# A change to a kernel

A Trainium2 kernel in Tile for eight cores. Each change is traced through the code before it is run; then its result is given, and at the end why.

## The inputs

From the reference program:

~~~python
kernel_name = 'mk_xattn_ffn_d1_seqx_r2_80f759'
_drawn_inputs = setup_float32
def setup_float32(seed: int=0):
    np.random.seed(seed)
    _w = jnp.asarray
    def _rec_inputs():
        import jax
        import jax.numpy as jnp
        _rk = jax.random.key(0)
        x = -0.000125 + 0.9999 * jax.random.normal(jax.random.fold_in(_rk, 1), (8, 100, 512), jnp.float32)
        _lenS = 100 - jax.random.randint(jax.random.fold_in(_rk, 7), (8,), 0, max(1, 100 // 4) + 1, jnp.int32)
        _lenS2 = 722 - jax.random.randint(jax.random.fold_in(_rk, 8), (8,), 0, max(1, 722 // 4) + 1, jnp.int32)
        _ctx_1024P = jax.random.normal(jax.random.fold_in(_rk, 11), (8, 16, 512), jnp.float32)
        _ctx_1024c = jax.random.dirichlet(jax.random.fold_in(_rk, 511), 0.3 * jnp.ones((16,), jnp.float32), (8, 722))
        _ctx_1024t = jnp.einsum('bsk,bkd->bsd', _ctx_1024c, _ctx_1024P)
        _ctx_1024t = _ctx_1024t * jax.lax.rsqrt(jnp.mean(jnp.square(_ctx_1024t)) + 1e-12) * 0.953939
        ctx_1024 = -1.78809e-06 + 0.0312453 * (_ctx_1024t + 0.3 * jax.random.normal(jax.random.fold_in(_rk, 611), (8, 722, 512), jnp.float32))
        return (x, ctx_1024)
    x, ctx_1024 = _rec_inputs()
    def _L0_xattn_setup():
        import jax, jax.numpy as jnp
        import numpy as np
        E, T, H, F = (16, 1024, 512, 2048)
        key = jax.random.key(0)
        kx, k1, k2, k3 = jax.random.split(key, 4)
        s = 1.0 / np.sqrt(H)
        return {'x': jax.random.normal(kx, (E, T, H), dtype=jnp.float32), 'w1': jax.random.normal(k1, (E, F, H), dtype=jnp.float32) * s, 'v1': jax.random.normal(k2, (E, F, H), dtype=jnp.float32) * s, 'w2': jax.random.normal(k3, (E, F, H), dtype=jnp.float32) * s}
    _L0_xattn_all = _L0_xattn_setup()
    _L0_xattn_in = {k: v for k, v in _L0_xattn_all.items() if k in ()}
    del _L0_xattn_all
    def _L0_ffn_setup():
        import jax, jax.numpy as jnp
        import numpy as np
        B, S, D, F, E = (2, 1024, 512, 1024, 16)
        key = jax.random.key(0)
        k = jax.random.split(key, 4)
        scale1 = float(np.sqrt(2.0 / D))
        scale2 = float(np.sqrt(2.0 / F))
        return {'h': jax.random.normal(k[0], (B, S, D), dtype=jnp.float32), 'router_w': jax.random.normal(k[1], (D, E), dtype=jnp.float32) * (1.0 / np.sqrt(D)), 'w1': jax.random.normal(k[2], (E, D, F), dtype=jnp.float32) * scale1, 'b1': jnp.zeros((E, F), dtype=jnp.float32), 'w2': jax.random.normal(k[3], (E, F, D), dtype=jnp.float32) * scale2, 'b2': jnp.zeros((E, D), dtype=jnp.float32)}
    _L0_ffn_all = _L0_ffn_setup()
    _L0_ffn_in = {k: v for k, v in _L0_ffn_all.items() if k in ('router_w', 'w1', 'b1', 'w2', 'b2')}
    del _L0_ffn_all
    return {'x': x, 'ctx_1024': ctx_1024, 'L0_ffn_router_w': _L0_ffn_in['router_w'], 'L0_ffn_w1': _L0_ffn_in['w1'], 'L0_ffn_b1': _L0_ffn_in['b1'], 'L0_ffn_w2': _L0_ffn_in['w2'], 'L0_ffn_b2': _L0_ffn_in['b2']}
def setup_float32(seed=0):
    import zlib
    import numpy as np
    out = dict(_drawn_inputs(seed))
    spreads = {'L0_ffn_b1': (0.0, 0.416), 'L0_ffn_b2': (0.0, 0.407)}
    factors = {}
    for name, (base, spread) in spreads.items():
        noise = np.random.default_rng([zlib.crc32(name.encode()), seed]).standard_normal(out[name].shape)
        drawn = base * np.exp(spread * noise) if base else spread * noise
        out[name] = jnp.asarray(drawn.astype(out[name].dtype))
    for name, factor in factors.items():
        out[name] = (out[name] * factor).astype(out[name].dtype)
    return out
def setup_inputs():
    return {k: jnp.asarray(v).astype(jnp.bfloat16) for k, v in setup_float32(0).items()}
~~~

## The kernel

This version passes the check below.

~~~python
import concourse.bass as bass
from concourse import mybir
BF = mybir.dt.bfloat16
F32 = mybir.dt.float32
U32 = mybir.dt.uint32
I32 = mybir.dt.int32
ACT = mybir.ActivationFunctionType
ALU = mybir.AluOpType
AX = mybir.AxisListType
ET = mybir.EngineType
G = [list(range(8))]
MESH = ("core_a", "core_b", "hbm")
T, D, S, E, F = 100, 512, 722, 16, 1024
NB = 8
CAP = 256
W = CAP - 2
XW = T + E + 1
def input_shard_spec():
    return {
        "x": (MESH, None, None),
        "ctx_1024": (MESH, None, None),
        "L0_ffn_w1": (MESH, None, None),
        "L0_ffn_b1": (MESH, None),
        "L0_ffn_w2": (MESH, None, None),
    }
def kernel(tc, ins, outs):
    nc = tc.nc
    x, ctx = ins["x"], ins["ctx_1024"]
    rw, w1, b1 = ins["L0_ffn_router_w"], ins["L0_ffn_w1"], ins["L0_ffn_b1"]
    w2, b2 = ins["L0_ffn_w2"], ins["L0_ffn_b2"]
    out = outs[0]
    SB = [min(128, S - 128 * j) for j in range(6)]
    PE, AC, DV = ET.PE, ET.Activation, ET.DVE
    with tc.sbuf_pool(name="sb", bufs=1) as pool, tc.psum_pool(name="ps", bufs=1) as psp, \
            tc.manual_schedule(engines={PE, AC, DV, ET.Pool}):
        def sb(shape, dt, name):
            return pool.tile(shape, dt, name=name)
        def ps(shape, dt, name, bank):
            return psp.tile(shape, dt, name=name, tag=f"b{bank}")
        x_sb = sb([T, D], BF, "x_sb")
        nc.sync.dma_start(out=x_sb[:], in_=x[0])
        xw = sb([128, 4, XW], BF, "xw")
        ctx_sb = sb([128, 6, D], BF, "ctx_sb")
        cf = ctx[0]
        nc.vector.memset(xw[:, :, T + E:], 1.0)
        nc.scalar.dma_start(out=ctx_sb[:, 0:2, :], in_=cf[0:256].rearrange("(q p) d -> p q d", p=128))
        nc.sync.dma_start(out=ctx_sb[:, 2:4, :], in_=cf[256:512].rearrange("(q p) d -> p q d", p=128))
        nc.scalar.dma_start(out=ctx_sb[:, 4, :], in_=cf[512:640])
        nc.sync.dma_start(out=ctx_sb[0:82, 5, :], in_=cf[640:722])
        nc.sync.dma_start(out=xw[:, :, T:T + E], in_=rw[:, :].rearrange("(k p) e -> p k e", p=128))
        w1_sb = sb([128, 2, 4, F], BF, "w1_sb")
        w2_sb = sb([128, 2, 8, D], BF, "w2_sb")
        b1_sb = sb([128, 2, F], BF, "b1_sb")
        b2_sb = sb([128, D], BF, "b2_sb")
        zero = sb([128, 512], BF, "zero")
        nc.vector.memset(zero[:], 0.0)
        ones = sb([128, CAP], BF, "ones")
        nc.vector.memset(ones[:], 1.0)
        ones32 = sb([T, 128], F32, "ones32")
        nc.vector.memset(ones32[:], 1.0)
        mhalf = sb([T, 1], F32, "mhalf")
        nc.vector.memset(mhalf[:], -0.5)
        qinc = sb([128, 2 * NB + 1], F32, "qinc")
        nc.vector.memset(qinc[:, 0:1], 1.0)
        qs = sb([128, NB], F32, "qs")
        nc.vector.memset(qs[:], 0.0)
        ohT = sb([128, T], BF, "ohT")
        nc.vector.memset(ohT[:], 0.0)
        nc.vector.memset(b2_sb[:], 0.0)
        ctxT = sb([128, 6, 4, 128], BF, "ctxT")
        nc.vector.memset(ctxT[:, 5, :, SB[5]:], 0.0)
        warm_in = sb([128, 1], F32, "warm_in")
        nc.vector.memset(warm_in[:], 0.0)
        dummy = sb([128, 1], F32, "dummy")
        nc.scalar.activation(out=dummy[:], in_=warm_in[:], func=ACT.Gelu_apprx_tanh)
        ident = sb([128, 128], BF, "ident")
        nc.gpsimd.affine_select(out=ident[:], in_=ones[:, :128], pattern=[[-1, 128]], compare_op=ALU.is_equal,
                                fill=0.0, base=0, channel_multiplier=1)
        tri = sb([T, T], BF, "tri")
        nc.gpsimd.affine_select(out=tri[:], in_=ones[:T, :T], pattern=[[1, T]], compare_op=ALU.is_gt,
                                fill=0.0, base=0, channel_multiplier=-1)
        iota_i = sb([128, CAP], I32, "iota_i")
        xall = [sb([128, NB, 256], BF, f"xall{i}") for i in range(2)]
        for i in range(2):
            nc.sync.dma_start(out=xall[i][96:].rearrange("p (a b) f -> p a (b f)", a=4), in_=zero[96:].unsqueeze(1).to_broadcast([32, 4, 512]))
        for e in range(2):
            for i in range(2):
                nc.sync.dma_start(out=w1_sb[:, e, :, i * 512:(i + 1) * 512],
                                  in_=w1[e, :, i * 512:(i + 1) * 512].rearrange("(k p) f -> p k f", p=128))
        iota0 = sb([T, E], F32, "iota0")
        iotab = sb([128, CAP], BF, "iotab")
        def pool_setup():
            nc.gpsimd.iota(iota_i[:], pattern=[[1, CAP]], base=0, channel_multiplier=0)
            nc.gpsimd.tensor_copy(iota0[:], iota_i[:T, :E])
            nc.gpsimd.tensor_scalar(out=iotab[:], in0=iota_i[:], scalar1=1.0, scalar2=None, op0=ALU.add)
            nc.gpsimd.memset(iotab[:, W:], -1.0)
        pool_setup()
        def ln_stats(srcs, name):
            st = sb([T, len(srcs), 6], F32, name + "_st")
            for i, src in enumerate(srcs):
                nc.vector.bn_stats(out=st[:, i], in_=src)
            mv = sb([T, 2], F32, name + "_mv")
            nc.vector.bn_aggr(out=mv[:], in_=st[:].rearrange("p a b -> p (a b)"))
            ve = sb([T, 1], F32, name + "_ve")
            nc.vector.tensor_scalar(out=ve[:], in0=mv[:, 1:2], scalar1=1e-5, scalar2=None, op0=ALU.add)
            rstd = sb([T, 1], F32, name + "_rstd")
            pw = nc.gpsimd.tensor_tensor(out=rstd[:], in0=ve[:], in1=mhalf[:], op=ALU.pow)
            nm = sb([T, 1], F32, name + "_nm")
            nc.vector.tensor_scalar(out=nm[:], in0=mv[:, 0:1], scalar1=-1.0, scalar2=None, op0=ALU.mult)
            return mv, rstd, nm, pw
        def warm(n, bank, cols=256):
            z = ps([128, cols], F32, "z", bank)
            for _ in range(n):
                nc.tensor.matmul(z[:], lhsT=zero[:, :128], rhs=zero[:, :cols], start=True, stop=True)
        warm(10, 7)
        xT_ps = ps([128, 4, T], BF, "xT_ps", 3)
        for k in range(4):
            nc.tensor.transpose(xT_ps[:, k], x_sb[:, k * 128:(k + 1) * 128], ident[:T, :T])
        nc.scalar.copy(xw[:, :, :T], xT_ps[:])
        mv1, rstd1, nm1, pw1 = ln_stats([x_sb[:]], "l1")
        with tc.issue_after(pw1.ins):
            nc.gpsimd.memset(b1_sb[:], 0.0)
        nc.sync.dma_start(out=b1_sb[0:1], in_=b1[:, :].rearrange("(o e) f -> o e f", o=1))
        dg = sb([T, 2, T], F32, "dg")
        nc.vector.tensor_scalar(out=dg[:, 0], in0=ident[:T, :T], scalar1=nm1[:], scalar2=None, op0=ALU.mult)
        mc = sb([128, 2 * T], F32, "mc")
        csn = sb([T, E], F32, "csn")
        x1_ps = [ps([128, 2, XW], F32, f"x1_ps{p}", (4, 5, 3)[p]) for p in range(2)]
        t32 = sb([128, 6, T], F32, "t32")
        g32 = sb([128, 6, T], F32, "g32")
        h = sb([128, 6, T], BF, "h")
        c32 = sb([128, 6, E + 1], F32, "c32")
        chl = sb([128, 6, 2, E + 1], BF, "chl")
        def ctx_t(j, copy):
            n = SB[j]
            tp = ps([128, 4, 128], BF, "tp", j % 3)
            for k in range(4):
                nc.tensor.transpose(tp[:, k, :n], ctx_sb[:n, j, k * 128:(k + 1) * 128], ident[:n, :n])
            copy(ctxT[:, j, :, :n], tp[:, :, :n])
        def mm1(j):
            for k in range(4):
                nc.tensor.matmul(x1_ps[j // 2][:, j % 2], lhsT=ctxT[:, j, k], rhs=xw[:, k], start=(k == 0), stop=(k == 3))
        def act1(p, eng):
            xp, s = x1_ps[p], slice(2 * p, 2 * p + 2)
            for i in range(2):
                nc.vector.scalar_tensor_tensor(out=t32[:, 2 * p + i], in0=mc[:, :T], scalar=xp[:, i, T + E:], in1=xp[:, i, :T],
                                               op0=ALU.mult, op1=ALU.add)
            mrb = mc[:, T:2 * T].unsqueeze(1).to_broadcast([128, 2, T])
            nc.vector.tensor_tensor(out=t32[:, s], in0=t32[:, s], in1=mrb, op=ALU.mult)
            nc.scalar.copy(c32[:, s], xp[:, :, T:])
            nc.scalar.copy(chl[:, s, 0], xp[:, :, T:])
            nc.scalar.activation(out=g32[:, s], in_=t32[:, s], func=ACT.Gelu_apprx_tanh)
            nc.gpsimd.tensor_tensor(out=chl[:, s, 1], in0=c32[:, s], in1=chl[:, s, 0], op=ALU.subtract)
            eng.tensor_tensor(out=h[:, s], in0=t32[:, s], in1=g32[:, s], op=ALU.mult)
        def mm2(p):
            for i in range(2):
                j, n = 2 * p + i, SB[2 * p + i]
                for l in range(2):
                    nc.tensor.matmul(lg_ps, lhsT=h[:n, j], rhs=chl[:n, j, l], start=False, stop=(j == 5 and l == 1))
                for a in range(2):
                    nc.tensor.matmul(x2_ps[a], lhsT=h[:n, j], rhs=ctx_sb[:n, j, a * 256:(a + 1) * 256], start=False, stop=(j == 5))
        vcopy, scopy = nc.vector.tensor_copy, nc.scalar.copy
        nc.vector.tensor_scalar(out=dg[:, 1], in0=ident[:T, :T], scalar1=rstd1[:], scalar2=None, op0=ALU.mult)
        ctx_t(0, scopy)
        ctx_t(1, vcopy)
        ctx_t(2, scopy)
        mc_ps = ps([128, 2 * T], F32, "mc_ps", 3)
        nc.tensor.matmul(mc_ps[:], lhsT=ones32[:], rhs=dg[:], start=True, stop=True)
        nc.vector.tensor_copy(mc[:], mc_ps[:])
        mm1(0)
        mm1(1)
        ctx_t(3, scopy)
        ctx_t(4, scopy)
        mm1(2)
        ctx_t(5, scopy)
        act1(0, nc.gpsimd)
        mm1(3)
        act1(1, nc.gpsimd)
        cs_ps = ps([T, E], F32, "cs_ps", 6)
        for k in range(4):
            nc.tensor.matmul(cs_ps[:], lhsT=ones[:, :T], rhs=xw[:, k, T:T + E], start=(k == 0), stop=(k == 3))
        x2a_ps = ps([T, 256], F32, "x2a_ps", 0)
        x2b_ps = ps([T, 256], F32, "x2b_ps", 7)
        x2_ps = (x2a_ps[:], x2b_ps[:])
        for a in range(2):
            nc.tensor.matmul(x2_ps[a], lhsT=ident[:T, :T], rhs=x_sb[:, a * 256:(a + 1) * 256], start=True, stop=False)
        x1_ps.append(ps([128, 2, XW], F32, "x1_ps2", 3))
        mm1(4)
        mm1(5)
        lg_ps = ps([T, E + 1], F32, "lg_ps", 4)[:]
        for k in range(4):
            nc.tensor.matmul(lg_ps, lhsT=xw[:, k, :T], rhs=xw[:, k, T:], start=(k == 0), stop=False)
        act1(2, nc.vector)
        nc.scalar.activation(out=dummy[:], in_=warm_in[:], func=ACT.Gelu)
        nc.vector.tensor_scalar(out=csn[:], in0=cs_ps[:], scalar1=-1.0 / D, scalar2=None, op0=ALU.mult)
        mm2(0)
        mm2(1)
        mm2(2)
        oall = sb([T, 2, NB], BF, "oall")
        with tc.collective(replica_groups=G, shared_outs=[oall[:], xall[0][:T], xall[1][:T]], sems=3, stream="o") as cc:
            nm2 = sb([T, 1], F32, "nm2")
            nc.vector.tensor_scalar(out=nm2[:], in0=lg_ps[:, E:], scalar1=-1.0 / D, scalar2=None, op0=ALU.mult)
            lg = sb([T, E], F32, "lg")
            nc.vector.scalar_tensor_tensor(out=lg[:], in0=csn[:], scalar=lg_ps[:, E:], in1=lg_ps[:, :E], op0=ALU.mult, op1=ALU.add)
            sq = sb([T, 256], BF, "sq")
            ss = sb([T, 2], F32, "ss")
            for a in range(2):
                nc.scalar.activation(out=sq[:], in_=x2_ps[a], func=ACT.Square, bias=nm2[:], accum_out=ss[:, a:a + 1])
            mx = sb([T, 8], F32, "mx")
            nc.vector.max(mx[:], lg[:])
            mi = sb([T, 8], U32, "mi")
            nc.vector.max_index(mi[:], mx[:], lg[:])
            mif = sb([T, 1], F32, "mif")
            nc.vector.tensor_copy(mif[:], mi[:, 0:1])
            oh = sb([T, E], BF, "oh")
            nc.vector.tensor_scalar(out=oh[:], in0=iota0[:], scalar1=mif[:], scalar2=None, op0=ALU.is_equal)
            var2 = sb([T, 1], F32, "var2")
            nc.vector.tensor_tensor(out=var2[:], in0=ss[:, 0:1], in1=ss[:, 1:2], op=ALU.add)
            nc.vector.tensor_scalar(out=var2[:], in0=var2[:], scalar1=1.0 / D, scalar2=1e-5, op0=ALU.mult, op1=ALU.add)
            incs = [cc.remote_dma_broadcast_einops(oall[:], oh[:].rearrange("p (s e) -> p s e", s=8), remote_sem=cc.sems[0],
                                                   rearrange="R p S e -> S p e R")]
            rstd2 = sb([T, 1], F32, "rstd2")
            nc.gpsimd.tensor_tensor(out=rstd2[:], in0=var2[:], in1=mhalf[:], op=ALU.pow)
            shift = sb([T, 1], F32, "shift")
            nc.vector.tensor_tensor(out=shift[:], in0=nm2[:], in1=rstd2[:], op=ALU.mult)
            xn2 = [sb([T, 256], BF, f"xn2{i}") for i in range(2)]
            nc.scalar.activation(out=xn2[0][:], in_=x2_ps[0], func=ACT.Identity, scale=rstd2[:], bias=shift[:])
            nc.vector.tensor_scalar(out=xn2[1][:], in0=x2_ps[1], scalar1=nm2[:], scalar2=rstd2[:],
                                    op0=ALU.add, op1=ALU.mult)
            for i in range(2):
                incs.append(cc.remote_dma_broadcast_einops(xall[i][:T], xn2[i][:], remote_sem=cc.sems[1 + i],
                                                           repeat="R p f -> S p R f"))
            for s, inc, dst in zip(cc.sems, incs, (oall[:], xall[0][:T], xall[1][:T])):
                cc.wait_inc(s, inc, acquire=[dst])
            sent = cc.last_trigger
        for i in range(2):
            for e in range(2):
                dma = nc.sync.dma_start(out=w2_sb[:, e, i * 4:(i + 1) * 4],
                                        in_=w2[e, i * 512:(i + 1) * 512].rearrange("(k p) f -> p k f", p=128))
                tc.add_manual_dep(dma.ins, sent.ins.name,
                                  mybir.DependencyInfo(mybir.DependencyClass.Sync, mybir.DependencyReason.DATA),
                                  reason="the tokens leave first")
        nc.sync.dma_start(out=b2_sb[0:E, :], in_=b2[:, :])
        pieces = ((0, 1), (2,), (3,))
        part = [sb([128, NB, len(p), T], BF, f"part{i}") for i, p in enumerate(pieces)]
        yr = [sb([128, NB, len(p), T], BF, f"yr{i}") for i, p in enumerate(pieces)]
        fall = [sb([T, NB, 256], BF, f"fall{i}") for i in range(2)]
        fin = [sb([T, 256], BF, f"fin{i}") for i in range(2)]
        with tc.collective(replica_groups=G, shared_outs=[t[:] for t in yr + fall], sems=5, stream="r") as cc:
            z = sb([T, 1], F32, "z")
            nc.vector.tensor_scalar(out=z[:], in0=mx[:, 0:1], scalar1=rstd2[:], scalar2=0.5, op0=ALU.mult, op1=ALU.mult)
            th = sb([T, 1], F32, "th")
            nc.scalar.activation(out=th[:], in_=z[:], func=ACT.Tanh)
            x2 = sb([T, D], F32, "x2")
            for a in range(2):
                nc.scalar.copy(x2[:, a * 256:(a + 1) * 256], x2_ps[a])
            gate = sb([T, 1], F32, "gate")
            nc.vector.tensor_scalar(out=gate[:], in0=th[:], scalar1=0.5, scalar2=0.5, op0=ALU.mult, op1=ALU.add)
            warm(9, 6, 512)
            oflat = oall[:].rearrange("p e b -> p (e b)")
            pc_ps = ps([128, 2, 2 * NB], F32, "pc_ps", 7)
            nc.tensor.matmul(pc_ps[:, 1], lhsT=ones[:T, :128], rhs=oflat, start=True, stop=True)
            nc.tensor.matmul(pc_ps[:T, 0], lhsT=tri[:], rhs=oflat, start=True, stop=True)
            ohT_ps = ps([E, T], BF, "ohT_ps", 6)
            nc.tensor.transpose(ohT_ps[:], oh[:], ident[:T, :T])
            nc.scalar.copy(ohT[:E], ohT_ps[:])
            bb_ps = ps([T, D], F32, "bb_ps", 5)
            nc.tensor.matmul(bb_ps[:], lhsT=ohT[:], rhs=b2_sb[:], start=True, stop=True)
            nc.vector.tensor_tensor_scan(out=qinc[:, 1:], data0=ones[:, :2 * NB], data1=pc_ps[:, 1], initial=1.0,
                                         op0=ALU.mult, op1=ALU.add)
            cn = sb([1, 3], F32, "cn")
            nc.gpsimd.tensor_scalar(out=cn[:, 0:2], in0=qinc[0:1, NB::NB], scalar1=-1.0, scalar2=float(W), op0=ALU.add, op1=ALU.min)
            nc.gpsimd.tensor_tensor(out=cn[:, 2:3], in0=cn[:, 1:2], in1=cn[:, 0:1], op=ALU.subtract)
            ci = sb([1, 4], I32, "ci")
            nc.gpsimd.tensor_scalar(out=ci[:, 0:3], in0=cn[:], scalar1=1.0, scalar2=None, op0=ALU.max)
            nc.gpsimd.tensor_copy(ci[:, 3:4], cn[:, 0:1])
            q = sb([T, 2 * NB], F32, "q")
            nc.vector.tensor_tensor(out=q[:], in0=pc_ps[:T, 0], in1=qinc[:T, :2 * NB], op=ALU.add)
            nc.vector.tensor_tensor(out=q[:], in0=q[:], in1=oflat, op=ALU.mult)
            nc.vector.tensor_tensor(out=qs[:T], in0=q[:, :NB], in1=q[:, NB:], op=ALU.add)
            P = sb([128, NB, CAP], BF, "P")
            for b in range(NB):
                nc.vector.tensor_scalar(out=P[:, b], in0=iotab[:], scalar1=qs[:, b:b + 1], scalar2=None, op0=ALU.is_equal)
            def widths(engine, et, *cols):
                return [nc.values_load(ci[0:1, c:c + 1], engines=[et], min_val=0, max_val=CAP,
                                       skip_runtime_bounds_check_because="clamped to the slots in use") for c in cols]
            aA, aB = widths(nc.scalar, AC, 0, 2)
            asr = [nc.scalar.shape_register(i) for i in range(4)]
            nc.scalar.move_shape(asr, [[(1, aA), (CAP, 2)], [(1, aA)], [(1, aB), (CAP, 2)], [(1, aA), (2 * CAP, 2)]])
            (off,) = widths(nc.vector, DV, 3)
            res = sb([T, D], F32, "res")
            nc.vector.scalar_tensor_tensor(out=res[:], in0=bb_ps[:], scalar=gate[:], in1=x2[:], op0=ALU.mult, op1=ALU.add)
            PT = sb([128, 2, NB, T], BF, "PT")
            def slots_to_tokens(m):
                pt = ps([128, NB, T], BF, "pt", m)
                for b in range(NB):
                    nc.tensor.transpose(pt[:, b], P[:T, b, m * 128:(m + 1) * 128], ident[:T, :T])
                nc.vector.tensor_copy(PT[:, m], pt[:])
            xs = [sb([128, 4, CAP], BF, f"xs{e}") for e in range(2)]
            gps = [ps([128, 2 * CAP], F32, f"gp{k}", (2, 3, 4, 7)[k]) for k in range(4)]
            for k in range(4):
                nc.tensor.matmul(gps[k][:], lhsT=zero[:, :128], rhs=zero[:], start=True, stop=True)
            nA, nAB, nB = widths(nc.tensor, PE, 0, 1, 2)
            sr = [nc.tensor.shape_register(i) for i in range(3)]
            nc.tensor.move_shape(sr, [[(1, nA)], [(1, nB)], [(1, nAB)]])
            for k in range(4):
                gp = gps[k]
                gd = gp[:, :CAP].shape_from_register(sr[2])
                for b in range(NB):
                    nc.tensor.matmul(gd, lhsT=xall[k // 2][:, b, (k % 2) * 128:(k % 2 + 1) * 128],
                                     rhs=P[:, b].shape_from_register(sr[2]), start=(b == 0), stop=(b == NB - 1))
                nc.scalar.activation(out=xs[0][:, k].shape_from_register(asr[1]), in_=gp[:, :CAP].shape_from_register(asr[1]), func=ACT.Copy)
                nc.vector.tensor_copy(xs[1][:, k], gp[:, bass.ds(off, CAP)])
            slots_to_tokens(0)
            slots_to_tokens(1)
            hT = [sb([128, 8, CAP], BF, f"hT{e}") for e in range(2)]
            for e in range(2):
                for c2 in range(4):
                    hp = ps([128, 2, CAP], F32, "hp", (5, 6, 0, 1)[c2])
                    for i in range(2):
                        c = 2 * c2 + i
                        hd = hp[:, i].shape_from_register(sr[e])
                        nc.tensor.matmul(hd, lhsT=b1_sb[:, e, c * 128:(c + 1) * 128],
                                         rhs=ones[:].shape_from_register(sr[e]), start=True, stop=False)
                        for k in range(4):
                            nc.tensor.matmul(hd, lhsT=w1_sb[:, e, k, c * 128:(c + 1) * 128],
                                             rhs=xs[e][:, k].shape_from_register(sr[e]), start=False, stop=(k == 3))
                    nc.scalar.activation(out=hT[e][:, 2 * c2:2 * c2 + 2].shape_from_register(asr[2 * e]),
                                         in_=hp[:].shape_from_register(asr[2 * e]), func=ACT.Gelu)
            ysb = sb([128, 2, 4, 128], BF, "ysb")
            yT = sb([128, 4, 2 * CAP], BF, "yT")
            def stage2(c):
                ya = ps([128, CAP], F32, "ya", (5, 6)[c % 2])
                yb = gps[c]
                for e, y in enumerate((ya, yb)):
                    yd = y[:, :CAP].shape_from_register(sr[e])
                    for k in range(8):
                        nc.tensor.matmul(yd, lhsT=w2_sb[:, e, k, c * 128:(c + 1) * 128],
                                         rhs=hT[e][:, k].shape_from_register(sr[e]), start=(k == 0), stop=(k == 7))
                nc.scalar.activation(out=yT[:, c, :CAP].shape_from_register(asr[1]), in_=ya[:].shape_from_register(asr[1]), func=ACT.Copy)
                nc.vector.tensor_copy(yT[:, c, bass.ds(off, CAP)], yb[:, :CAP])
            def y_rows(c):
                tp = ps([128, 2, 128], BF, "typ", c % 2)
                for m in range(2):
                    nc.tensor.transpose(tp[:, m], yT[:, c, m * 128:(m + 1) * 128], ident[:])
                scopy(ysb[:, :, c], tp[:])
            def ungather(c):
                i, j = (0, c) if c < 2 else (c - 1, 0)
                for g in range(2):
                    up = ps([128, 4, T], F32, "up", ((2, 3), (4, 5), (6, 2), (3, 4))[c][g])
                    for m in range(2):
                        nc.tensor.matmul(up[:], lhsT=ysb[:, m, c], rhs=PT[:, m, 4 * g:4 * g + 4], start=(m == 0), stop=(m == 1))
                    (vcopy if g else scopy)(part[i][:, 4 * g:4 * g + 4, j], up[:])
            stage2(0)
            stage2(1)
            y_rows(0)
            stage2(2)
            y_rows(1)
            ungather(0)
            stage2(3)
            y_rows(2)
            ungather(1)
            y_rows(3)
            ungather(2)
            ungather(3)
            for i in range(3):
                inc = cc.remote_dma_broadcast_einops(yr[i][:].rearrange("p r c t -> p r (c t)"),
                                                     part[i][:].rearrange("p s c t -> p s (c t)"),
                                                     remote_sem=cc.sems[i], rearrange="R p S f -> S p R f")
                cc.wait_inc(cc.sems[i], inc, acquire=[yr[i][:]])
            for i, p in enumerate(pieces):
                sm = ps([T, len(p), 128], F32, "sm", (7, 0, 1)[i])
                for j in range(len(p)):
                    for b in range(NB):
                        nc.tensor.matmul(sm[:, j], lhsT=yr[i][:, b, j], rhs=ident[:], start=(b == 0), stop=(b == NB - 1))
                lo, hi, H = p[0] * 128, (p[-1] + 1) * 128, p[0] // 2
                nc.vector.scalar_tensor_tensor(out=fin[H][:, lo - 256 * H:hi - 256 * H], in0=sm[:].rearrange("t c d -> t (c d)"),
                                               scalar=gate[:], in1=res[:, lo:hi], op0=ALU.mult, op1=ALU.add)
                if i != 1:
                    inc = cc.remote_dma_broadcast_einops(fall[H][:], fin[H][:], remote_sem=cc.sems[3 + H], repeat="R p f -> S p R f")
                    cc.wait_inc(cc.sems[3 + H], inc, acquire=[fall[H][:]])
                    nc.sync.dma_start(out=out[:, :, H * 256:(H + 1) * 256].rearrange("b t d -> t b d"), in_=fall[H][:])
~~~

## The check

Each version is built for the chip and then run in the instruction-level simulator with its race detector on. The run must end, and the outputs must be finite and agree with the reference within bounds. A version can fail by a data race, a semaphore race, a deadlock, NaN or inf, wrong values, a read of memory that it has not written, or a refusal by the build. The simulator fills memory that was never written with NaN and refuses most reads of bytes that still belong to an earlier tile. Tile gives a tile its slot at its first write; tiles of one tag take their slots in the order in which the code first writes them, while other ready work may be reordered; a deadlock over slots is found when the kernel is built.

## Change 1, to the kernel above

~~~diff
--- before.py
+++ after.py
@@ -1,5 +1,6 @@
 import concourse.bass as bass
 from concourse import mybir
+from concourse.replica_groups import get_cc_xor_peer_info
 BF = mybir.dt.bfloat16
 F32 = mybir.dt.float32
 U32 = mybir.dt.uint32
@@ -46,8 +47,9 @@
         nc.scalar.dma_start(out=ctx_sb[:, 0:2, :], in_=cf[0:256].rearrange("(q p) d -> p q d", p=128))
         nc.sync.dma_start(out=ctx_sb[:, 2:4, :], in_=cf[256:512].rearrange("(q p) d -> p q d", p=128))
         nc.scalar.dma_start(out=ctx_sb[:, 4, :], in_=cf[512:640])
+        rw_sb = sb([128, 4, E], BF, "rw_sb")
+        nc.sync.dma_start(out=rw_sb[:], in_=rw[:, :].rearrange("(k p) e -> p k e", p=128))
         nc.sync.dma_start(out=ctx_sb[0:82, 5, :], in_=cf[640:722])
-        nc.sync.dma_start(out=xw[:, :, T:T + E], in_=rw[:, :].rearrange("(k p) e -> p k e", p=128))
         w1_sb = sb([128, 2, 4, F], BF, "w1_sb")
         w2_sb = sb([128, 2, 8, D], BF, "w2_sb")
         b1_sb = sb([128, 2, F], BF, "b1_sb")
@@ -164,6 +166,7 @@
         ctx_t(0, scopy)
         ctx_t(1, vcopy)
         ctx_t(2, scopy)
+        nc.vector.tensor_copy(xw[:, :, T:T + E], rw_sb[:])
         mc_ps = ps([128, 2 * T], F32, "mc_ps", 3)
         nc.tensor.matmul(mc_ps[:], lhsT=ones32[:], rhs=dg[:], start=True, stop=True)
         nc.vector.tensor_copy(mc[:], mc_ps[:])
@@ -279,7 +282,11 @@
             nc.vector.tensor_tensor(out=q[:], in0=q[:], in1=oflat, op=ALU.mult)
             nc.vector.tensor_tensor(out=qs[:T], in0=q[:, :NB], in1=q[:, NB:], op=ALU.add)
             P = sb([128, NB, CAP], BF, "P")
-            for b in range(NB):
+            for b in range(2):
+                dist = sb([128, CAP], BF, f"dist{b}")
+                nc.scalar.activation(out=dist[:], in_=iotab[:], func=ACT.Abs, scale=-1.0, bias=qs[:, b:b + 1])
+                nc.scalar.activation(out=P[:, b], in_=dist[:], func=ACT.Relu, scale=-1.0, bias=1.0)
+            for b in range(2, NB):
                 nc.vector.tensor_scalar(out=P[:, b], in0=iotab[:], scalar1=qs[:, b:b + 1], scalar2=None, op0=ALU.is_equal)
             def widths(engine, et, *cols):
                 return [nc.values_load(ci[0:1, c:c + 1], engines=[et], min_val=0, max_val=CAP,
@@ -357,12 +364,25 @@
             stage2(2)
             y_rows(1)
             ungather(0)
+            ungather(1)
             stage2(3)
             y_rows(2)
-            ungather(1)
             y_rows(3)
             ungather(2)
             ungather(3)
+            def to_rank0(H):
+                sem = cc.sems[3 + H]
+                scopy(fall[H][:, 0], fin[H][:])
+                for arm in tc.SwitchCoreId([ET.Pool, ET.SP], n=128):
+                    r = arm.logical % 8
+                    peers = [get_cc_xor_peer_info(arm.logical - r + q, q, node_id_4=arm.node_id_4) for q in range(8)]
+                    if r == 0:
+                        cc.wait_inc(sem, sum(bin(p.peer_dma_mask).count("1") for p in peers[1:]), acquire=[fall[H][:]])
+                        nc.sync.dma_start(out=out[:, :, H * 256:(H + 1) * 256].rearrange("b t d -> t b d"), in_=fall[H][:])
+                    else:
+                        p = peers[r]
+                        cc.remote_dma(fall[H][:, r], fin[H][:], remote_sem=sem, pid=p.peer_pid,
+                                      routing_id=p.peer_routing_id, dma_engine_mask=p.peer_dma_mask)
             for i in range(3):
                 inc = cc.remote_dma_broadcast_einops(yr[i][:].rearrange("p r c t -> p r (c t)"),
                                                      part[i][:].rearrange("p s c t -> p s (c t)"),
@@ -377,6 +397,4 @@
                 nc.vector.scalar_tensor_tensor(out=fin[H][:, lo - 256 * H:hi - 256 * H], in0=sm[:].rearrange("t c d -> t (c d)"),
                                                scalar=gate[:], in1=res[:, lo:hi], op0=ALU.mult, op1=ALU.add)
                 if i != 1:
-                    inc = cc.remote_dma_broadcast_einops(fall[H][:], fin[H][:], remote_sem=cc.sems[3 + H], repeat="R p f -> S p R f")
-                    cc.wait_inc(cc.sems[3 + H], inc, acquire=[fall[H][:]])
-                    nc.sync.dma_start(out=out[:, :, H * 256:(H + 1) * 256].rearrange("b t d -> t b d"), in_=fall[H][:])
+                    to_rank0(H)
~~~

### Trace

1. The hunks, in order.
 (a) A new import, `get_cc_xor_peer_info`.
 (b) A new tile `rw_sb` [128,4,16] BF16 takes the router weights by a sync DMA, ahead of the DMA of context block 5. The DMA straight into `xw[:, :, T:T + E]` goes.
 (c) A VectorE copy `rw_sb` to `xw[:, :, T:T + E]` after `ctx_t(2, scopy)`.
 (d) `P[:, 0]` and `P[:, 1]` come from two ScalarE activations each, through `dist0` and `dist1` [128,256] BF16; `range(2, NB)` stays on VectorE.
 (e) `ungather(1)` moves ahead of `stage2(3)`; it touches banks 4 and 5.
 (f) `to_rank0(H)` replaces the last broadcasts: `fall[H]`, `fin[H]`, semaphores 3 and 4, `out`.

2. Router weights. Columns 100 to 115 of `xw` now have one writer, the copy in (c). The readers are `mm1` (`rhs=xw[:, k]`), the `cs_ps` matmuls and the `lg_ps` matmuls (`rhs=xw[:, k, T:]`). The first is `mm1(0)`, printed after the copy. Column 116 is memset and columns 0 to 99 come from `nc.scalar.copy(xw[:, :, :T], xT_ps[:])`. So all 117 columns have a writer before the first read, and Tile orders copy after DMA and matmul after copy. Shapes agree at [128,4,16], both BF16 in SBUF. Tile growth is 128 bytes per partition here.

3. Does the copy block VectorE in a cycle? Its neighbours are the `vcopy` of `ctx_t(1)` before and `nc.vector.tensor_copy(mc[:], mc_ps[:])` after. It waits only for a DMA from an input, which waits on no VectorE work. No cycle arises.

4. One-hot rows on ScalarE. `dist = Abs(-iotab + qs)` and `P = Relu(-dist + 1)`. `iotab` is 1..254 at columns 0..253 and -1 at columns 254 and 255.
 For `qs` = 5: column 4 gives dist 0 and P 1; columns 3 and 5 give dist 1 and P 0; column 254 gives dist 6 and P 0.
 For `qs` = 0 (a token not kept, or rows 100 to 127 by `nc.vector.memset(qs[:], 0.0)`): column 0 gives dist 1, P 0; column 254 gives |1 + 0| = 1, P 0. This is the edge case, and it comes out exactly zero.
 For `qs` = 255, beyond W: column 253 gives dist 1, P 0, as equality did.

5. Does rounding of `dist` to BF16 hurt? Distances up to 256 are exact integers in BF16; larger ones round to large values, and Relu still gives 0. The affine step on ScalarE is one fused multiply-add in fp32 with immediate or per-partition operands, as the Trainium skill says under "ScalarE: Activation LUTs". The operands are integers, so the sum is exact. `bias=qs[:, b:b + 1]` is fp32 [128,1] in SBUF, and `bias=1.0` is an immediate. The same page puts abs and relu in every table set. Legal and exact.

6. Order around those activations. ScalarE has before them the copy into `ohT`, the Tanh and the `x2` copies; after them the `widths(nc.scalar, ...)` loads. They need `qs` from VectorE and `iotab` from the Pool queue. VectorE's work up to `qs` needs `pc_ps` and `qinc`, with no wait on a later ScalarE instruction. The matmuls read `P[:, b]` for b = 0 to 7 later in the text, and the transposes read `P[:T, b, ...]` later still. `dist0` and `dist1` have different names, so they share no slot: 1024 bytes in all.

7. `ungather(1)` earlier. Its inputs: `ysb[:, m, 1]` is written by `y_rows(1)`, printed before; `PT` comes from `slots_to_tokens`. Its destination `part[0]`, j = 1.
 Banks: `ungather(1)` takes (4, 5).
 Bank 4: `gps[2]`, last used as `yb` in `stage2(2)`, then `up`.
 Bank 5: `hp`, `ya` of stage 0, `ya` of stage 2, then `up`.
 `stage2(3)` uses bank 6 (`ya`) and `gps[3]` in bank 7. Nothing of `stage2(3)` lives in 4 or 5, so its move past `ungather(1)` changes no tag's order of first writes.
 Later: `ungather(2)` has banks 6 and 2, `ungather(3)` has 3 and 4. Bank 6 follows `ya` of stage 3, bank 4 follows `up` of `ungather(1)`. Each predecessor named here is read by a copy, or `hp` by its Gelu activation, printed before its successor's first write. No slot deadlock appears.

8. The gather to rank 0. Peer arithmetic: the call has core `base + q` and xor `q`, with `base` = `arm.logical - r`, a multiple of 8. (base + q) xor q = base. So rank 5 takes `peers[5]`, whose peer is rank 0, and writes slot `fall[H][:, 5]`. Rank 0 itself writes slot 0 by `scopy(fall[H][:, 0], fin[H][:])`. Slots 0..7 all get one writer on rank 0, with [100,256] on both sides.

9. Semaphore counts. Rank 0 waits for the sum over q = 1..7 of the mask bits of core `base + q` towards rank 0; each sender passes that same `p.peer_dma_mask`. So the target is the full total if each engine in the mask adds one; how `cc.remote_dma` increments is in no printed line. `sems[3]` serves H = 0 and `sems[4]` H = 1, once each, with one wait for the full sum, so no partial count can satisfy it. The broadcasts of `yr` use `sems[0..2]` only.

10. Does the local write of slot 0 race with the read? The read is the SP DMA of `fall[H][:]` after the wait with `acquire=[fall[H][:]]`. Tile sees the ScalarE write of slot 0 and the later accesses to the tile, so it orders them. The remote writes land in bytes of slots 1 to 7, disjoint from slot 0. On other ranks slot 0 is written and never read.

11. Is `fin[H]` complete when it is sent? For H = 0 the call follows piece (0,1), which writes columns 0 to 255. For H = 1, piece 1 writes 0 to 127, piece 2 writes 128 to 255, and `if i != 1` lets the send happen after i = 2 only. Complete.

12. Can rank 0's wait block the others? All three `yr` broadcasts are printed before the sum loop, so rank 0 has sent its parts before it enters the arm. The seven senders need only those parts. No cycle between cores. The engines of the switch are Pool and SP; the store is on SP and the remote DMA's issuing engine is hidden in `cc`.

13. The removed stores. Formerly every core wrote all of `out[:, :, H * 256:(H + 1) * 256]`; now only the arm with `r == 0` does. On ranks 1 to 7 `out` is never written. Does the check look at those copies? `out` has shape [8, 100, 512] and is the same on every core; no printed line states which core's copy is compared. If all were, NaN would be met there. If rank 0's alone counts, `fall` supplies all 8 batches and two halves of 256 columns: complete. The deciding line is not printed.

14. Weighing. Hunks (b) to (e) close on values, banks and order. The riskiest new access is the SP read of `fall[H]` on rank 0, closed by `cc.wait_inc(sem, sum(...), acquire=[fall[H][:]])`. What remains open is the unwritten `out` on seven cores and the builder's treatment of a wait that stands in one arm only. The name `to_rank0` and its consistent peer sums suit an output taken from rank 0. The forecast is a pass, with NaN in an unwritten output as the main alternative.

Verdict before the run: it passes the check (chance of passing: 66 in 100).

### Result

The version passed the check.

## Why change 1 passed

A near version read memory that it had not written, or went out of bounds:

~~~text
concourse.bass_interp.WorkerFailure: Worker process crashed during simulation: 4 (exit code 1), 5 (exit code 1), 6 (exit code 1), 7 (exit code 1), 8 (exit code 1)
Worker 4 raised RuntimeError: Attempt to read data for sbuf tensor fall0_375 (id: 64) accessed memory that's partially uninitialized
(The other workers' errors are in this exception's `raised`, and on stderr.)
~~~

From that version to this one:

~~~diff
--- before.py
+++ after.py
@@ -374,9 +374,10 @@
                 sem = cc.sems[3 + H]
                 scopy(fall[H][:, 0], fin[H][:])
-                for arm in tc.SwitchCoreId([ET.Pool], n=128):
+                for arm in tc.SwitchCoreId([ET.Pool, ET.SP], n=128):
                     r = arm.logical % 8
                     peers = [get_cc_xor_peer_info(arm.logical - r + q, q, node_id_4=arm.node_id_4) for q in range(8)]
                     if r == 0:
                         cc.wait_inc(sem, sum(bin(p.peer_dma_mask).count("1") for p in peers[1:]), acquire=[fall[H][:]])
+                        nc.sync.dma_start(out=out[:, :, H * 256:(H + 1) * 256].rearrange("b t d -> t b d"), in_=fall[H][:])
                     else:
                         p = peers[r]
@@ -398,3 +399,2 @@
                 if i != 1:
                     to_rank0(H)
-                    nc.sync.dma_start(out=out[:, :, H * 256:(H + 1) * 256].rearrange("b t d -> t b d"), in_=fall[H][:])
~~~

The place most likely to break is the store of `fall[H]`. Only rank 0 gets slots 1 to 7: each other rank pushes `fin[H]` into `fall[H][:, r]` on rank 0. Elsewhere, `scopy(fall[H][:, 0], fin[H][:])` fills one slot of eight.

The passing version puts `nc.sync.dma_start(...)` inside `if r == 0`, behind `cc.wait_inc(sem, ..., acquire=[fall[H][:]])`. That call executes nothing by itself; the store, a later read of an acquired buffer, waits in its arm for that arm's full count. All eight slots are then written.

The near version switches `[ET.Pool]` alone and stores after the join, on every core. On the seven others the store reads slots 1 to 7 that nothing wrote. The message names `fall0_375` as "partially uninitialized", which fits one slot in eight, first met for H = 0. It does not name the instruction, but the store is the only instruction in the code that reads `fall[H]`. Waiting longer could not help there, since no sender targets those cores. The rule, that a store may not read never-written memory, is the checker's; the code shows who writes.

On a chip. No chip run of this version is shown, and a pass in the simulator leaves that open.

The trace in hindsight. Step 13 saw that only `r == 0` stores, and steps 8 and 10 that every slot there has a writer and the acquired read follows; that decided it. Step 12 is false in "The seven senders need only those parts": each `fin` sums eight sources (`for b in range(NB)`) and needs `gate` and `res`. Its question also assumed a blocking wait; as called here, `cc.wait_inc` itself holds no engine. Steps 9 and 13 rested on left-out lines. The pass settles that the announced totals were met in the run and that unwritten `out` on the other cores does not fail the check. No step named the store after the join as the hazard.

To carry over. When a broadcast becomes a gather to one core and nothing writes the other slots on the remaining cores, check that every whole-buffer read sits in the arm of the core that receives all slots and waits on the acquired buffer.
